# A change to a kernel

A Trainium2 kernel in Tile for eight cores. Each change is traced through the code before it is run; then its result is given, and at the end why.

## The inputs

The reference program's inputs, by name, type and shape, before any split over the cores:

~~~text
x: bfloat16 [4, 32, 32, 16]
L0_conv_M: bfloat16 [32, 32, 1, 32, 32, 1]
L0_conv_Wp: bfloat16 [32, 32, 1, 32, 32, 1]
L0_conv_G: bfloat16 [32, 32, 3, 3, 16, 16]
L1_conv_M: bfloat16 [32, 32, 1, 32, 32, 1]
L1_conv_Wp: bfloat16 [32, 32, 1, 32, 32, 1]
L1_conv_G: bfloat16 [32, 32, 3, 3, 16, 16]
L2_conv_M: bfloat16 [32, 32, 1, 32, 32, 1]
L2_conv_Wp: bfloat16 [32, 32, 1, 32, 32, 1]
L2_conv_G: bfloat16 [32, 32, 3, 3, 16, 16]
L3_conv_h0: bfloat16 [16, 16, 1, 1]
L3_conv_numerators: bfloat16 [4, 16, 16, 8, 8]
L3_conv_denumerator: bfloat16 [16, 16, 8, 8]
~~~

## The kernel

This version passes the check below. Parts that the changes do not touch are left out, as marked.

~~~python
import numpy as np
import ml_dtypes
import concourse.bass as bass
import concourse.tile as tile
from concourse import mybir
BF = mybir.dt.bfloat16
F32 = mybir.dt.float32
ALU = mybir.AluOpType
AF = mybir.ActivationFunctionType
AX = mybir.AxisListType
ET = mybir.EngineType
EPS = 1e-5
CORES = ("core_a", "core_b", "hbm")
N_STAGES = 12
OFFS = (0, 1, 2, 3)
def input_shard_spec():
    spec = {}
    for l in range(3):
        spec[f"L{l}_conv_M"] = (CORES, None, None, None, None, None)
        spec[f"L{l}_conv_Wp"] = (CORES, None, None, None, None, None)
        spec[f"L{l}_conv_G"] = (CORES, None, None, None, None, None)
    spec["L3_conv_h0"] = (None, CORES, None, None)
    spec["L3_conv_numerators"] = (None, None, CORES, None, None)
    spec["L3_conv_denumerator"] = (None, CORES, None, None)
    return spec
def _tables():
    bf = ml_dtypes.bfloat16
# ... lines 28 to 34 left out
        axis=1).astype(np.float32)
    tt, c = (p // 16) % 2, p % 16
# ... lines 37 to 51 left out
    for s in range(8):
        for u in range(8):
            ph = w0 * (k1 * (s + 1) + k2 * (u + 1))
            tw[s * 8 + u, 0, :544] = np.cos(ph)
            tw[s * 8 + u, 1, :544] = -np.sin(ph)
    for s, u in [(0, j) for j in range(9)] + [(j, 0) for j in range(1, 9)]:
        ph = w0 * (k1 * s + k2 * u)
        tw[64, 0, :544] += np.cos(ph)
        tw[64, 1, :544] += -np.sin(ph)
    tw[64, 0, 544:] = 1.0
    tw = tw.reshape(65, 1280)
    hi = tw.astype(bf)
    t["tw"] = np.stack([hi, (tw - hi.astype(np.float64)).astype(bf)], axis=1).reshape(65, 2560)
    wk = np.where((k2 == 0) | (k2 == 16), 1.0, 2.0) / 1024.0
    s, u = np.meshgrid(np.arange(32), np.arange(32), indexing="ij")
    s, u = s.ravel(), u.ravel()
    ph = w0 * (k1[:, None] * s[None, :] + k2[:, None] * u[None, :])
    ic = np.zeros((2, 640, 1024), np.float64)
    ic[0, :544] = wk[:, None] * np.cos(ph)
    ic[1, :544] = -wk[:, None] * np.sin(ph)
    t["ic"] = ic.reshape(2, 5, 128, 1024).transpose(2, 1, 0, 3).reshape(128, 10240).astype(np.float32).astype(bf)
    u4, v = p // 32, p % 32
    sel = np.zeros((128, 8, 4, 4), np.float32)
    sel[p, v % 8, u4, v // 8] = 1.0
    t["sel"] = sel.reshape(128, 128).astype(bf)
    ri = np.zeros((8, 128, 4, 4, 32), np.float32)
    v8, i = p // 16, p % 16
    for r in range(8):
        for vb in range(4):
            for q in range(128):
                if i[q] // 2 == r:
                    ri[r, q, vb, i[q] % 2, vb * 8 + v8[q]] = 1.0
    t["ri"] = ri.reshape(8, 128, 512).astype(bf)
    return t
def kernel(tc, ins, outs):
    nc = tc.nc
    out = outs[0]
    tabs = {k: nc.inline_tensor(v, name=f"tab_{k}") for k, v in _tables().items()}
    hp = nc.dram_tensor("h_pad", [16, 2, 32, 64], BF)
    from contextlib import ExitStack
    with ExitStack() as es:
        ctx = es.enter_context
        cst = ctx(tc.sbuf_pool(name="cst", bufs=1))
        wk = ctx(tc.sbuf_pool(name="wk", bufs=2))
        dpool = ctx(tc.sbuf_pool(name="dpool", bufs=3))
        img = ctx(tc.sbuf_pool(name="img", bufs=2))
        psc = ctx(tc.psum_pool(name="psc", bufs=1))
        clk = {"pe": 0.0, "a": 0.0, "d": 0.0}
        freed = [0.0] * 8
        held = set()
        def bank(shape, dt, keep=None):
            i = min((i for i in range(8) if i not in held), key=lambda i: freed[i])
            if keep is not None:
                held.add(i)
                slot_of[keep] = i
            clk["pe"] = max(clk["pe"], freed[i])
            freed[i] = max(clk.values()) + 700
            slot_of["new"] = i
            return psc.tile(shape, dt, name=f"cv{i}")
        slot_of = {}
        def const(name, shape, dt, src, eng):
            tl = cst.tile(shape, dt, name=name)
            eng.dma_start(out=tl[:], in_=src)
            return tl
        X = [[cst.tile([128, 8, 16], BF, name=f"x_{l}_{b}") for b in range(4)] for l in range(3)]
        XO = [[cst.tile([128, 16], BF, name=f"xo_{l}_{b}") for b in range(4)] for l in range(3)]
        XT = [None] + [[cst.tile([128, 8, 128], BF, name=f"xt_{l}_{b}") for b in range(4)] for l in (1, 2)]
        XW = [[None] * 4 for l in range(3)]
        RX = [cst.tile([128, 8, 16], BF, name=f"rx_{b}") for b in range(4)]
        YL = cst.tile([64, 8, 32], BF, name="yl")
        x = ins["x"]
        def load_x(b, eng):
            eng.dma_start(out=X[0][b][:], in_=x[b].rearrange("(k u) v c -> (u v) k c", u=4))
        G = [cst.tile([128, 5, 512], BF, name=f"g_{l}") for l in range(3)]
        taps = {0: (0, 1), 1: (3, 4), 2: (6, 7), 3: (2, 5), 4: (8, None)}
        def load_g(l, engs):
            src = ins[f"L{l}_conv_G"].rearrange("r j h w c f -> r (h w c) j f")
            n = 0
            def go(out, in_):
                nonlocal n
                engs[n % len(engs)].dma_start(out=out, in_=in_)
                n += 1
            for r in range(4):
                lo = 32 * r
                dst = G[l][lo:lo + 32].rearrange("p k (j f) -> p k j f", f=16)
                for k in range(3):
                    go(dst[:, k], src[r, 48 * k:48 * k + 32])
                go(dst[0:16, 3], src[r, 32:48])
                go(dst[16:32, 3], src[r, 80:96])
                go(dst[0:16, 4], src[r, 128:144])
                go(G[l][lo + 16:lo + 32, 4, :], tabs["negi"][r])
        ones = cst.tile([128, 128], BF, name="ones")
        nc.vector.memset(ones[:], 1.0 / 2048)
        eps = cst.tile([128, 1], F32, name="eps")
        nc.vector.memset(eps[:], EPS)
        warm = cst.tile([128, 1], F32, name="warm")
        load_x(0, nc.sync)
        ident = const("ident", [128, 128], BF, tabs["ident"][:, :], nc.scalar)
        gnat = cst.tile([128, 10, 16, 16], BF, name="gnat")
        nc.sync.dma_start(
            out=gnat[:, 0:9].rearrange("p t c f -> p (t c f)"), in_=ins["L0_conv_G"].rearrange("r j h w c f -> (r j) (h w c f)"))
        nc.scalar.activation(warm[:], eps[:], AF.Sqrt)
        gmask = const("gmask", [128, 2, 2, 8], F32, tabs["gmask"][:, :].rearrange("p (a h g) -> p a h g", a=2, h=2), nc.sync)
        nc.sync.dma_start(out=gnat[:, 9].rearrange("p c f -> p (c f)"), in_=tabs["neg1"][:, :])
        load_x(1, nc.sync)
        WN, MN, WT, MT, RS = {}, {}, {}, {}, {}
        WB = {}
        def load_wb(l, eng):
            WB[l] = wk.tile([128, 4, 2, 1024], BF, name="wb")
            src = ins[f"L{l}_conv_Wp"].rearrange("i j a p q b -> i j (a p q b)")
            cuts = ((0, 512), (512, 1024)) if l == 0 else ((0, 1024),)
            for lo, hi in cuts:
                for g in range(2):
                    for r in (0, 2, 1, 3):
                        eng.dma_start(
                            out=WB[l][:, r, g, lo:hi],
                            in_=src[r, 16 + 8 * g:24 + 8 * g, lo:hi].unsqueeze(1).to_broadcast([8, 16, hi - lo]))
                if lo == 0:
                    yield
        def load_wb_all(l):
            list(load_wb(l, nc.sync))
        wb0 = load_wb(0, nc.sync)
        next(wb0)
        def load_wm(l, eng):
            MN[l] = wk.tile([128, 1024], BF, name="mnat")
            WN[l] = wk.tile([128, 1024], BF, name="wnat")
            eng.dma_start(out=MN[l][:], in_=ins[f"L{l}_conv_M"].rearrange("i j a p q b -> (i j) (a p q b)"))
            eng.dma_start(out=WN[l][:], in_=ins[f"L{l}_conv_Wp"].rearrange("i j a p q b -> (i j) (a p q b)"))
# ... lines 180 to 184 left out
        for b in range(4):
            nc.sync.dma_start(
                out=XO[0][b][:], in_=x[b, bass.ds(pid * 4, 4)].rearrange("u v c -> (u v) c"))
        dmask = const("dmask", [128, 16], F32, tabs["dmask"][:, :], nc.sync)
        jf = const("jf", [128, 24], F32, tabs["jf"][:, :], nc.sync)
        WZ = [cst.tile([128, 8, 4, 32], BF, name=f"wz_{i}") for i in range(2)]
        FZ = [cst.tile([128, 4, 96], F32, name=f"fz_{i}") for i in range(2)]
        for z in WZ + FZ:
            nc.gpsimd.memset(z[:], 0.0)
        half = cst.tile([128, 8], F32, name="half")
        nc.gpsimd.memset(half[:], -0.5)
        one1 = cst.tile([128, 1], BF, name="one1")
        nc.gpsimd.memset(one1[:], 1.0)
        Q = []
        for i in range(2):
            pair = []
            for h in range(2):
                q = cst.tile([128, 34, 34], BF, name=f"q_{i}_{h}")
                (nc.gpsimd if i else nc.vector).memset(q[:], 0.0)
                pair.append(q)
            Q.append(pair)
        SP = {}
        AD, IMG, R, D, ACC, ST, XD, F = {}, {}, {}, {}, {}, {}, {}, {}
        def use(eng, ns):
            k = "a" if eng is nc.scalar else "d" if eng is nc.vector else None
            if k:
                clk[k] = max(clk[k], clk["pe"]) + ns
        XZ = []
        def zeros_late():
            for b in range(4):
                if not b:
                    HS["hs"] = cst.tile([128, 8, 64], BF, name="hs")
                    nc.gpsimd.memset(HS["hs"][:], 0.0)
                z = cst.tile([128, 240], BF, name=f"xz_{b}")
                nc.gpsimd.memset(z[:], 0.0)
                XZ.append(z)
        def gturn(k):
            dst = G[0][:, k].bitcast(F32).rearrange("p (j f) -> p f j", f=8)
            t0, t1 = taps[k][0], taps[k][1] if taps[k][1] is not None else 9
            src = gnat[:].rearrange("p t c f -> p (t c f)").bitcast(F32).rearrange(
                "p (t c f) -> p f t c", c=16, f=8)[:, :, t0:t1 + 1:t1 - t0, :]
            nc.vector.transpose(dst, src)
        def warm_pe(n):
            junk = bank([128, 512], F32)
            for _ in range(n):
                nc.tensor.matmul(junk[:, 0:128], ones[:], ones[:], start=True, stop=True)
        def turn(l, which):
            nat = (MN if which == "m" else WN)[l]
            ps = bank([128, 8, 128], BF)
            for k in range(8):
                nc.tensor.transpose(ps[:, k, :], nat[:, 128 * k:128 * k + 128], ident[:])
            if which == "m":
                tl = wk.tile([128, 8, 128], BF, name="mt")
                MT[l] = tl
                nc.scalar.copy(tl[:], ps[:])
                use(nc.scalar, 1000)
                freed[slot_of["new"]] = clk["a"] + 100
            else:
                WT[l] = WZ[l % 2]
                nc.vector.tensor_copy(
                    WT[l][:, :, :, 0:16], ps[:].rearrange("p k (r j) -> p k r j", r=4)[:, :, :, 0:16])
                use(nc.vector, 400)
                freed[slot_of["new"]] = clk["d"] + 100
        def rowsum(l):
            ps = bank([128, 1], F32)
            for k in range(8):
                nc.tensor.matmul(ps[:], MT[l][:, k, :], one1[:], start=(k == 0), stop=(k == 7))
            RS[l] = wk.tile([128, 1], F32, name="rs")
            nc.scalar.copy(RS[l][:], ps[:])
        def square(l, b, eng):
            x2 = wk.tile([128, 128], BF, name="x2")
            xf = X[l][b][:].rearrange("p k c -> p (k c)")
            eng.tensor_tensor(out=x2[:], in0=xf, in1=xf, op=ALU.mult)
            ST[l, b] = [x2]
            use(eng, 400)
        def moments(l, b):
            x2 = ST[l, b][0]
            xf = X[l][b][:].rearrange("p k c -> p (k c)")
            ps = bank([128, 2, 128], F32)
            clk["pe"] += 300
            nc.tensor.matmul(ps[:, 0, :], ones[:], xf, start=True, stop=True)
            nc.tensor.matmul(ps[:, 1, :], ones[:], x2[:], start=True, stop=True)
            me = wk.tile([128, 2, 8], F32, name="me")
            nc.vector.tensor_reduce(
                out=me[:], in_=ps[:].rearrange("p q (k g e) -> p q g k e", k=8, g=8), axis=AX.XY, op=ALU.add)
            ST[l, b].append(me)
            use(nc.vector, 330)
            freed[slot_of["new"]] = clk["d"] + 100
        def variance(l, b, eng):
            me = ST[l, b][1]
            va = wk.tile([128, 8], F32, name="va")
            eng.tensor_tensor(out=va[:], in0=me[:, 0], in1=me[:, 0], op=ALU.mult)
            eng.tensor_tensor(out=va[:], in0=me[:, 1], in1=va[:], op=ALU.subtract)
            eng.tensor_scalar(out=va[:], in0=va[:], scalar1=0.0, scalar2=EPS, op0=ALU.max, op1=ALU.add)
            ST[l, b].append(va)
        def affine(l, b, eng):
            _, me, va = ST[l, b]
            ad = cst.tile([128, 2, 8], F32, name=f"ad_{l}_{b}")
            if eng is nc.vector:
                sq = wk.tile([128, 8], F32, name="sq")
                nc.scalar.activation(sq[:], va[:], AF.Sqrt)
                eng.reciprocal(ad[:, 0], sq[:])
            else:
                eng.tensor_tensor(out=ad[:, 0], in0=va[:], in1=half[:], op=ALU.pow)
            eng.tensor_tensor(out=ad[:, 1], in0=me[:, 0], in1=ad[:, 0], op=ALU.mult)
            AD[l, b] = ad
            pr = wk.tile([128, 2, 2, 8], F32, name="pr")
            eng.tensor_tensor(
                out=pr[:], in0=ad[:].unsqueeze(2).to_broadcast([128, 2, 2, 8]),
                in1=gmask[:], op=ALU.mult)
            ST[l, b].append(pr)
        def columns(l, b):
            pr = ST[l, b][3]
            sd = wk.tile([128, 4], F32, name="sd")
            src = pr[:].rearrange("p a h g -> p (a h) g")
            nc.vector.tensor_reduce(out=sd[:], in_=src, axis=AX.X, op=ALU.add)
            ST[l, b].append(sd)
            use(nc.vector, 100)
        def widen(l, b, eng):
            xd = wk.tile([128, 8, 8, 16], BF, name="xd", bufs=4)
            eng.tensor_copy(xd[:], X[l][b][:].unsqueeze(2).to_broadcast([128, 8, 8, 16]))
            XD[l, b] = xd
            use(eng, 335)
        def planes(l, b, rows=((0, 32),)):
            sd = ST[l, b][4]
            pss = []
            for i in range(1 if b else 2):
                xd = XD[l, b]
                ps = bank([128, 32, 32], BF)
                for k in range(8):
                    nc.tensor.transpose(
                        ps[:, 4 * k:4 * k + 4, :].rearrange("p u v -> p (u v)"),
                        xd[:, k].rearrange("p a c -> p (a c)"), ident[:])
                pss.append(ps)
            mine = slot_of["new"]
            q0, q1 = Q[(l * 4 + b) % 2]
            clk["pe"] += 700
            IMG[l, b] = [None] * 3
            for lo, hi in rows:
                nc.vector.tensor_scalar(
                    out=q1[:, 1 + lo:1 + hi, 1:33], in0=pss[0][:, lo:hi], scalar1=sd[:, 1:2], scalar2=sd[:, 3:4],
                    op0=ALU.mult, op1=ALU.add)
                use(nc.vector, 720)
                nc.scalar.activation(
                    q0[:, 1 + lo:1 + hi, 1:33], pss[-1][:, lo:hi], AF.Identity, bias=sd[:, 2:3], scale=sd[:, 0:1])
                clk["a"] = max(clk["a"], clk["d"])
                use(nc.scalar, 1100)
                freed[mine] = clk["a"] + 100
                yield
        def plane_of(l, b, half):
            sd = ST[l, b][4]
            src = XT[l][b][:].rearrange("p r (u v) -> p (r u) v", v=32)
            q = Q[(l * 4 + b) % 2][half]
            if half:
                nc.scalar.activation(
                    q[:, 1:33, 1:33], src, AF.Identity, bias=sd[:, 3:4], scale=sd[:, 1:2])
                use(nc.scalar, 1100)
            else:
                IMG[l, b] = [None] * 3
                nc.gpsimd.tensor_scalar(
                    out=q[:, 1:33, 1:33], in0=src, scalar1=sd[:, 0:1], scalar2=sd[:, 2:3],
                    op0=ALU.mult, op1=ALU.add)
        def planes_all(l, b):
            list(planes(l, b))
        def taps_of(l, b, n, eng, lo=0, hi=34):
            q0, q1 = Q[(l * 4 + b) % 2]
            rows = 34 if n == 0 else 32
            hi = min(hi, rows)
            if lo == 0:
                IMG[l, b][n] = img.tile([128, rows, 32], BF, name=f"i{n}")
            t = IMG[l, b][n]
            in0 = (q0[:, :, 0:32], q0[:, 0:32, 2:34], q0[:, 2:34, 2:34])[n]
            in1 = (q1[:, :, 1:33], q1[:, 1:33, 2:34], q1[:, 1:33, 1:33])[n]
            eng.tensor_tensor(out=t[:, lo:hi], in0=in0[:, lo:hi], in1=in1[:, lo:hi], op=ALU.add)
            use(eng, 20 * (hi - lo))
        def first(l, bs):
            n = len(bs)
            ps = bank([128, n, 16], F32)
            clk["pe"] += 200 * n
            for i, b in enumerate(bs):
                for k in range(8):
                    nc.tensor.matmul(ps[:, i], MT[l][:, k, :], X[l][b][:, k, :], start=(k == 0), stop=(k == 7))
            f = wk.tile([128, n, 8, 2], F32, name=f"f{n}", bufs=2)
            nc.scalar.copy(f[:].rearrange("p n g e -> p n (g e)"), ps[:])
            use(nc.scalar, 100)
            for i, b in enumerate(bs):
                F[l, b] = f[:, i]
        def first_end(l, b):
            f, ad = F[l, b], AD[l, b]
            sh = [128, 8, 2]
            nc.gpsimd.tensor_tensor(out=f, in0=f, in1=ad[:, 0].unsqueeze(2).to_broadcast(sh), op=ALU.mult)
            t = wk.tile([128, 8], F32, name="ft")
            nc.gpsimd.tensor_scalar(out=t[:], in0=ad[:, 1], scalar1=RS[l][:], scalar2=None, op0=ALU.mult)
            nc.gpsimd.tensor_tensor(out=f, in0=f, in1=t[:].unsqueeze(2).to_broadcast(sh), op=ALU.subtract)
            r = cst.tile([128, 16], F32, name=f"r_{l}_{b}")
            nc.gpsimd.tensor_tensor(out=r[:], in0=f.rearrange("p g e -> p (g e)"), in1=XO[l][b][:], op=ALU.add)
            R[l, b] = r
# ... lines 382 to 398 left out
        def fuse(l, b, eng):
            sp = SP[l, b]
            ss = wk.tile([128, 4, 2], F32, name="ss")
            eng.tensor_tensor(out=ss[:], in0=sp[:, :, :, 0], in1=sp[:, :, :, 1], op=ALU.add)
            fz = FZ[b % 2][:, :, 16:96].rearrange("p r (g s) -> p r g s", s=40)[:, :, :, 0:8]
            sh = [128, 4, 2, 8]
            eng.tensor_tensor(
                out=fz, in0=ss[:].unsqueeze(3).to_broadcast(sh),
                in1=jf[:, 0:8].unsqueeze(1).unsqueeze(1).to_broadcast(sh), op=ALU.mult)
        def wend(l, b, fast):
            acc = ACC[l, b]
            xn = XO[l + 1][b][:] if l < 2 else XZ[b][:, 112:128]
            pr = wk.tile([128, 16, 16], F32, name="prod")
            mask = dmask[:].unsqueeze(2).to_broadcast([128, 16, 16])
            if fast:
                nc.vector.tensor_tensor(out=pr[:], in0=acc[:], in1=mask, op=ALU.mult)
                sec = wk.tile([128, 16], F32, name="sec")
                nc.vector.tensor_reduce(out=sec[:], in_=pr[:].rearrange("p j f -> p f j"), axis=AX.X, op=ALU.add)
                nc.vector.tensor_tensor(out=xn, in0=R[l, b][:], in1=sec[:], op=ALU.subtract)
            else:
                nc.scalar.copy(pr[:], acc[:])
                use(nc.scalar, 290)
                tt = nc.gpsimd.tensor_tensor
                tt(out=pr[:], in0=pr[:], in1=mask, op=ALU.mult)
                for n in (8, 4, 2, 1):
                    tt(out=pr[:, 0:n], in0=pr[:, 0:n], in1=pr[:, n:2 * n], op=ALU.add)
                tt(out=xn, in0=R[l, b][:], in1=pr[:, 0], op=ALU.subtract)
            held.discard(slot_of["acc"])
            freed[slot_of["acc"]] = max(clk["pe"], clk["a"])
            if l < 2:
                share(X[l + 1][b], xn, sems[4 * l + b])
                xw = wk.tile([128, 8, 16], BF, name="xw")
                nc.gpsimd.tensor_copy(xw[:], xn.unsqueeze(1).to_broadcast([128, 8, 16]))
                XW[l + 1][b] = xw
        def turn_own(l, b):
            ps = bank([128, 128], BF)
            nc.tensor.transpose(ps[:], XW[l][b][:].rearrange("p a c -> p (a c)"), ident[:])
            xt = wk.tile([128, 128], BF, name="xto")
            nc.scalar.copy(xt[:], ps[:])
            use(nc.scalar, 250)
            share(XT[l][b], xt[:], sems[14 + 4 * (l - 1) + b])
        def share(dst, src, sem, pat="R p f -> S p R f"):
            inc = cc.remote_dma_broadcast_einops(dst[:], src, remote_sem=sem, repeat=pat)
            cc.wait_inc(sem, inc, acquire=[dst[:]])
        HS = {}
        def filt_load():
            HS["tw"] = const("tw", [65, 2, 2, 640], BF, tabs["tw"][:, :].rearrange("p (h a f) -> p h a f", h=2, a=2), nc.sync)
            HS["ic"] = const(
                "big", [128, 5, 2, 1024], BF, tabs["ic"][:, :].rearrange("p (q a f) -> p q a f", q=5, a=2), nc.sync)
            HS["sel"] = const("sel", [128, 8, 16], BF, tabs["sel"][:, :].rearrange("p (a f) -> p a f", a=8), nc.sync)
            HS["gsum"] = const("gsum", [128, 128], F32, tabs["gsum"][:, :], nc.sync)
            HS["ri"] = const(
                "ri", [128, 4, 128], BF, tabs["ri"][bass.ds(pid, 1)].rearrange("o p (a f) -> p (o a) f", a=4), nc.sync)
            nat = cst.tile([64, 64], BF, name="tapnat")
            nc.sync.dma_start(out=nat[0:32], in_=ins["L3_conv_denumerator"].rearrange("i j s t -> (i j) (s t)"))
            nc.sync.dma_start(out=nat[32:64], in_=ins["L3_conv_numerators"][0].rearrange("i j s t -> (i j) (s t)"))
            h0 = cst.tile([32, 1], BF, name="h0")
            nc.sync.dma_start(out=h0[:], in_=ins["L3_conv_h0"].rearrange("i j a b -> (i j) (a b)"))
            HS["nat"], HS["h0"] = nat, h0
        def filt_spec():
            tp = cst.tile([65, 64], BF, name="taps")
            nc.gpsimd.memset(tp[64:65, 0:32], 1.0)
            nc.gpsimd.memset(tp[64:65, 32:64], 0.0)
            ps = bank([64, 64], BF)
            nc.tensor.transpose(ps[:], HS["nat"][:], ident[0:64, 0:64])
            nc.scalar.copy(tp[0:64, :], ps[:])
            HS["tp"] = tp
        def filt_freq():
            tp = HS["tp"]
            sp = cst.tile([128, 5, 2, 64], F32, name="spec")
# ... lines 469 to 478 left out
            t = [cst.tile([128, 5, 32], F32, name=f"ht{i}") for i in range(4)]
            hh = cst.tile([128, 5, 2, 32], BF, name="hh")
            HS["hh"], HS["t"] = hh, t
            HS["ops"] = [
# ... lines 483 to 486 left out
                (hh[:, :, 1, :], t[2][:], t[0][:], ALU.mult)]
        def filt_ops(lo, hi):
            for dst, a, b, op in HS["ops"][lo:hi]:
                nc.gpsimd.tensor_tensor(out=dst, in0=a, in1=b, op=op)
        def filt_rec(q):
            t = HS["t"]
            nc.vector.reciprocal(t[0][:, q], t[0][:, q])
            use(nc.vector, 220)
        def filt_taps():
# ... lines 496 to 511 left out
            pw = cst.tile([128, 64, 56], BF, name="pw")
# ... lines 513 to 517 left out
        def filt_blocks(vb):
            if vb == 0:
                HS["p4"] = cst.tile([128, 4, 32, 2, 32], BF, name="big")
                HS["n3"] = cst.tile([128, 4, 4, 32], BF, name="n3")
            nc.gpsimd.tensor_copy(
                HS["p4"][:, vb].rearrange("p u j t -> p j u t"),
                HS["pw"][:, :, 24 - 8 * vb:56 - 8 * vb].rearrange("p (j u) t -> p j u t", j=2))
        def spread(b):
            ps = bank([128, 16], F32)
            for rho in range(8):
                nc.tensor.matmul(
                    ps[:], XZ[b][:, 112 - 16 * rho:240 - 16 * rho], HS["sel"][:, rho, :],
                    start=(rho == 0), stop=(rho == 7))
            xs = cst.tile([128, 16], BF, name=f"xs_{b}")
            nc.scalar.copy(xs[:], ps[:])
            use(nc.scalar, 200)
            share(RX[b], xs[:], sems[8 + b])
        def sums(b):
            s3 = cst.tile([128, 2], F32, name=f"s3_{b}")
            xf = RX[b][:].rearrange("p r f -> p (r f)")
            junk = wk.tile([128, 128], BF, name="junk")
            nc.scalar.activation(junk[:], xf, AF.Square, accum_out=s3[:, 1:2])
            nc.vector.tensor_reduce(out=s3[:, 0:1], in_=xf, axis=AX.X, op=ALU.add)
            use(nc.scalar, 400)
            use(nc.vector, 200)
            HS["s3", b] = s3
        def group(b, eng):
            ps = bank([128, 2], F32)
            nc.tensor.matmul(ps[:], HS["gsum"][:], HS["s3", b][:], start=True, stop=True)
            me = cst.tile([128, 2], F32, name=f"me3_{b}")
# ... lines 548 to 551 left out
            va = cst.tile([128, 2], F32, name=f"va3_{b}")
# ... lines 553 to 555 left out
            sq = cst.tile([128, 1], F32, name=f"sq3_{b}")
# ... lines 557 to 564 left out
        def norm(b, eng):
            me, sq = HS["g3", b]
            src = RX[b][:].rearrange("p r (u w) -> p w (r u)", w=4)
            rs = cst.tile([128, 1], F32, name=f"rs3_{b}")
            if eng is nc.vector:
                eng.reciprocal(rs[:], sq[:])
            else:
                rs = sq
            eng.tensor_scalar(
                out=HS["n3"][:, :, b, :], in0=src, scalar1=me[:, 0:1], scalar2=rs[:],
                op0=ALU.subtract, op1=ALU.mult)
            use(eng, 400)
        def last(lo, hi, sem, parts=(16,)):
# ... lines 578 to 593 left out
            yh = cst.tile([64, nb, 33], F32, name=f"yh_{lo}")
            nc.gpsimd.memset(yh[:], 0.0)
            nc.scalar.copy(yh[:, :, 1:33], y[64:128])
            ys = cst.tile([64, nb, 32], BF, name=f"ys_{lo}")
# ... lines 598 to 603 left out
        def store(b):
            o = wk.tile([32, 32, 8, 2], BF, name="osb", bufs=4)
# ... lines 606 to 616 left out
        YA3 = cst.tile([64, 8, 3, 32], BF, name="ya3")
        bufs_in = [X[l][b][:] for l in range(1, 3) for b in range(4)] + [XT[l][b][:] for l in (1, 2) for b in range(4)] + [RX[b][:] for b in range(4)] + [YA3[:], YL[:]]
        with tc.collective(replica_groups=[list(range(8))], shared_outs=bufs_in, sems=22) as cc:
            with tc.manual_schedule(engines={ET.PE, ET.Activation, ET.DVE, ET.Pool}):
                sems = list(cc.sems)
                vec, pool = nc.vector, nc.gpsimd
                warm_pe(14)
                square(0, 0, vec)
                widen(0, 0, vec)
                moments(0, 0)
                warm_pe(12)
                variance(0, 0, vec)
                affine(0, 0, vec)
                columns(0, 0)
                pl = planes(0, 0, ((0, 18), (18, 32)))
                next(pl)
                gturn(0)
                warm_pe(18)
                widen(0, 1, pool)
                square(0, 1, pool)
                square(0, 2, pool)
                gturn(1)
                taps_of(0, 0, 0, vec, 0, 19)
                gturn(2)
                taps_of(0, 0, 1, vec, 0, 18)
                gturn(3)
                taps_of(0, 0, 2, vec, 0, 17)
                gturn(4)
                list(pl)
                taps_of(0, 0, 2, pool, 17, 34)
                taps_of(0, 0, 0, vec, 19, 34)
                taps_of(0, 0, 1, pool, 18, 34)
                moments(0, 1)
                variance(0, 1, pool)
                clk["d"] = 3000
                hooks = {}
                def at(st, chunk, fn, *a):
                    hooks.setdefault(8 * st + chunk, []).append((fn, a))
                for st in range(N_STAGES):
                    l, b = divmod(st, 4)
                    l2, b2 = divmod(st + 2, 4)
                    l1, b1 = divmod(st + 1, 4)
                    l0, b0 = divmod(st - 1, 4)
                    c1 = 1 if st else 4
                    if l2 < 3 and st:
                        at(st, 0, square, l2, b2, pool)
                    if 0 < l1 < 3:
                        at(st, 0, plane_of, l1, b1, 0)
                    if st:
                        at(st, 1, fuse, l0, b0, vec)
                    if st % 4 == 1 and l < 2 and st > 1:
                        pass
                    if l1 == 0:
                        at(st, c1, planes_all, l1, b1)
                    elif l1 < 3:
                        at(st, 1, plane_of, l1, b1, 1)
                    if st % 4 == 1 and l < 2:
                        at(st, 1, turn, l + 1, "m")
                    if st % 4 == 2 and l < 2:
                        at(st, 1, rowsum, l + 1)
                    if st % 4 == 0 and st:
                        at(st, 1, turn, l, "w")
                    if st == 1:
# ... lines 680 to 684 left out
                    if st == 11:
                        at(st, 1, spread, 1)
                        at(st, 1, group, 0, pool)
                    if 2 <= st < 10:
                        at(st, 1, turn_own, (st - 2) // 4 + 1, b2)
                    if l2 < 3:
                        at(st, c1, moments, l2, b2)
                    if 0 < l1 < 3:
                        at(st, 1, taps_of, l1, b1, 0, vec)
                    if l2 < 3:
                        if st:
                            at(st, 1, first, l2, [b2] if st > 1 else [0, 1, 2, 3])
                        at(st, c1, variance, l2, b2, pool)
                    if st:
                        at(st, 1, wpart, l0, b0, range(8))
                        if st == 1:
                            at(st, 1, first_end, 0, 0)
                        at(st, 1, wend, l0, b0, st == N_STAGES - 1)
                    if l1 == 0:
                        at(st, c1 + 1, taps_of, l1, b1, 0, vec)
                    if l2 < 3:
                        at(st, 4 if st else 6, affine, l2, b2, pool)
                    if l1 < 3:
                        at(st, 4 if st else 5, taps_of, l1, b1, 2, pool)
                        at(st, 5, taps_of, l1, b1, 1, pool)
                    if l2 < 3:
                        at(st, 6 if st else 7, columns, l2, b2)
                        if l2 == 0:
                            at(st, 2 + 5 * st, widen, l2, b2, pool)
                        if st > 1:
                            at(st, 7, first_end, l2, b2)
                at(1, 7, first_end, 0, 1)
                at(2, 6, first_end, 0, 2)
                at(2, 7, first_end, 0, 3)
                at(0, 3, affine, 0, 1, pool)
                hooks[4].insert(0, (columns, (0, 1)))
                at(0, 4, turn, 0, "w")
                at(0, 6, turn, 0, "m")
                for l in (1, 2):
                    at(4 * l - 4, 2, load_g, l, [nc.sync])
                    at(4 * l - 4, 2, load_wm, l, nc.sync)
                    at(4 * l - 2, 2, load_wb_all, l)
                at(1, 2, filt_load)
# ... lines 728 to 749 left out
                def is_fused(r, n):
                    return n % 2 == r % 2
# ... lines 752 to 754 left out
                for t in range(5 * total + max(OFFS)):
# ... lines 756 to 758 left out
                    for r in range(4):
                        tau = t - OFFS[r]
                        if not 0 <= tau < 5 * total:
                            continue
                        n, k = divmod(tau, 5)
# ... lines 764 to 768 left out
                        if k == 0:
                            ps_of[r] = bank([128, 512], F32, r)
                            if r == 0 and n % 4 == 0:
                                D[l, b, h] = dpool.tile([128, 4, 1024], BF, name="d")
                                if h == 0:
                                    SP[l, b] = wk.tile([128, 4, 2, 2], F32, name="sp", bufs=3)
                        ps = ps_of[r]
                        im = IMG[l, b][max(0, k - 2)][32 * r:32 * r + 32]
                        dy = k if k < 3 else 0
                        g = G[l][32 * r:32 * r + 32, k, :]
                        if fused:
                            nc.tensor.matmul(
                                ps[:], g[:, 256 + 128 * u:384 + 128 * u],
                                im[:, 16 * h + dy:16 * h + dy + 16, :].rearrange("p u v -> p (u v)"),
                                start=(k == 0), stop=(k == 4), tile_position=(32 * r, 0))
                        else:
                            for c in (0, 1):
                                y = 16 * h + 8 * u + 4 * c + dy
                                nc.tensor.matmul(
                                    ps[:, 256 * c:256 * c + 256],
                                    im[:, y:y + 4, :].rearrange("p u v -> p (u v)"), g[:, 0:256],
                                    start=(k == 0 and c == 0), stop=(k == 4 and c == 1), tile_position=(32 * r, 0))
                        if k == 4:
                            held.discard(slot_of[r])
                        if k == 4 and fused:
                            junk = wk.tile([128, 512], BF, name="fj")
                            nc.vector.scalar_tensor_tensor(
                                out=junk[:], in0=ps[:], scalar=0.0, in1=WB[l][:, r, u, 512 * h:512 * h + 512],
                                op0=ALU.min, op1=ALU.mult, accum_out=SP[l, b][:, r, u, h:h + 1])
                            clk["d"] = max(clk["d"], clk["pe"] + 330) + 602
                            freed[slot_of[r]] = clk["d"] + 60
                        elif k == 4:
                            d = D[l, b, h][:, r, 512 * u:512 * u + 512]
                            now = clk["pe"] + 330
                            while fused_at and fused_at[0] < t:
                                fused_at.pop(0)
                            due = now + 263 * (fused_at[0] - t) if fused_at else 1e12
                            done = max(clk["d"], now) + 598
                            if done + max(0, done - due) < max(clk["a"], now) + 478:
                                clk["d"] = max(clk["d"], now) + 598
                                freed[slot_of[r]] = clk["d"] + 60
                                nc.vector.tensor_scalar(
# ... lines 811 to 831 left out
~~~

## The check

Each version is built for the chip and then run in the instruction-level simulator with its race detector on. The run must end, and the outputs must be finite and agree with the reference within bounds. A version can fail by a data race, a semaphore race, a deadlock, NaN or inf, wrong values, a read of memory that it has not written, or a refusal by the build. The simulator fills memory that was never written with NaN and refuses most reads of bytes that still belong to an earlier tile. Tile gives a tile its slot at its first write; tiles of one tag take their slots in the order in which the code first writes them, while other ready work may be reordered; a deadlock over slots is found when the kernel is built.

## Change 1, to the kernel above

~~~diff
--- before.py
+++ after.py
@@ -71,6 +71,11 @@
     ic[1, :544] = -wk[:, None] * np.sin(ph)
     t["ic"] = ic.reshape(2, 5, 128, 1024).transpose(2, 1, 0, 3).reshape(128, 10240).astype(np.float32).astype(bf)
     u4, v = p // 32, p % 32
+    sh = np.zeros((128, 2, 4, 34), np.float32)
+    sh[p, 0, u4, v + 1] = 1.0
+    sh[p, 1, u4, v] = 1.0
+    t["shift"] = sh.reshape(128, 272).astype(bf)
+    t["edge"] = np.stack([tt, 1 - tt], axis=1).astype(np.float32).astype(bf)
     sel = np.zeros((128, 8, 4, 4), np.float32)
     sel[p, v % 8, u4, v // 8] = 1.0
     t["sel"] = sel.reshape(128, 128).astype(bf)
@@ -115,7 +120,7 @@
             return tl
         X = [[cst.tile([128, 8, 16], BF, name=f"x_{l}_{b}") for b in range(4)] for l in range(3)]
         XO = [[cst.tile([128, 16], BF, name=f"xo_{l}_{b}") for b in range(4)] for l in range(3)]
-        XT = [None] + [[cst.tile([128, 8, 128], BF, name=f"xt_{l}_{b}") for b in range(4)] for l in (1, 2)]
+        XT = [None] + [[cst.tile([128, 8, 136], BF, name=f"xt_{l}_{b}") for b in range(4)] for l in (1, 2)]
         XW = [[None] * 4 for l in range(3)]
         RX = [cst.tile([128, 8, 16], BF, name=f"rx_{b}") for b in range(4)]
         YL = cst.tile([64, 8, 32], BF, name="yl")
@@ -123,7 +128,7 @@
         def load_x(b, eng):
             eng.dma_start(out=X[0][b][:], in_=x[b].rearrange("(k u) v c -> (u v) k c", u=4))
         G = [cst.tile([128, 5, 512], BF, name=f"g_{l}") for l in range(3)]
-        taps = {0: (0, 1), 1: (3, 4), 2: (6, 7), 3: (2, 5), 4: (8, None)}
+        taps = {0: (1, 2), 1: (4, 5), 2: (7, 8), 3: (0, 6), 4: (3, 9)}
         def load_g(l, engs):
             src = ins[f"L{l}_conv_G"].rearrange("r j h w c f -> r (h w c) j f")
             n = 0
@@ -136,10 +141,10 @@
                 dst = G[l][lo:lo + 32].rearrange("p k (j f) -> p k j f", f=16)
                 for k in range(3):
                     go(dst[:, k], src[r, 48 * k:48 * k + 32])
-                go(dst[0:16, 3], src[r, 32:48])
+                go(G[l][lo:lo + 16, 3, :], tabs["negi"][r])
                 go(dst[16:32, 3], src[r, 80:96])
-                go(dst[0:16, 4], src[r, 128:144])
-                go(G[l][lo + 16:lo + 32, 4, :], tabs["negi"][r])
+                go(dst[0:16, 4], src[r, 32:48])
+                go(dst[16:32, 4], src[r, 128:144])
         ones = cst.tile([128, 128], BF, name="ones")
         nc.vector.memset(ones[:], 1.0 / 2048)
         eps = cst.tile([128, 1], F32, name="eps")
@@ -149,10 +154,10 @@
         ident = const("ident", [128, 128], BF, tabs["ident"][:, :], nc.scalar)
         gnat = cst.tile([128, 10, 16, 16], BF, name="gnat")
         nc.sync.dma_start(
-            out=gnat[:, 0:9].rearrange("p t c f -> p (t c f)"), in_=ins["L0_conv_G"].rearrange("r j h w c f -> (r j) (h w c f)"))
+            out=gnat[:, 1:10].rearrange("p t c f -> p (t c f)"), in_=ins["L0_conv_G"].rearrange("r j h w c f -> (r j) (h w c f)"))
         nc.scalar.activation(warm[:], eps[:], AF.Sqrt)
         gmask = const("gmask", [128, 2, 2, 8], F32, tabs["gmask"][:, :].rearrange("p (a h g) -> p a h g", a=2, h=2), nc.sync)
-        nc.sync.dma_start(out=gnat[:, 9].rearrange("p c f -> p (c f)"), in_=tabs["neg1"][:, :])
+        nc.sync.dma_start(out=gnat[:, 0].rearrange("p c f -> p (c f)"), in_=tabs["neg1"][:, :])
         load_x(1, nc.sync)
         WN, MN, WT, MT, RS = {}, {}, {}, {}, {}
         WB = {}
@@ -203,6 +208,13 @@
                 (nc.gpsimd if i else nc.vector).memset(q[:], 0.0)
                 pair.append(q)
             Q.append(pair)
+        A = [cst.tile([128, 34, 34], BF, name=f"a_{i}") for i in range(2)]
+        XW2 = [cst.tile([128, 288], BF, name=f"xw_{i}") for i in range(2)]
+        for z in A + XW2:
+            nc.gpsimd.memset(z[:], 0.0)
+        HS = {}
+        HS["shift"] = const("shift", [128, 2, 136], BF, tabs["shift"][:, :].rearrange("p (h f) -> p h f", h=2), nc.sync)
+        HS["edge"] = const("edge", [128, 2], BF, tabs["edge"][:, :], nc.sync)
         SP = {}
         AD, IMG, R, D, ACC, ST, XD, F = {}, {}, {}, {}, {}, {}, {}, {}
         def use(eng, ns):
@@ -220,7 +232,7 @@
                 XZ.append(z)
         def gturn(k):
             dst = G[0][:, k].bitcast(F32).rearrange("p (j f) -> p f j", f=8)
-            t0, t1 = taps[k][0], taps[k][1] if taps[k][1] is not None else 9
+            t0, t1 = taps[k]
             src = gnat[:].rearrange("p t c f -> p (t c f)").bitcast(F32).rearrange(
                 "p (t c f) -> p f t c", c=16, f=8)[:, :, t0:t1 + 1:t1 - t0, :]
             nc.vector.transpose(dst, src)
@@ -296,8 +308,11 @@
         def columns(l, b):
             pr = ST[l, b][3]
             sd = wk.tile([128, 4], F32, name="sd")
-            src = pr[:].rearrange("p a h g -> p (a h) g")
-            nc.vector.tensor_reduce(out=sd[:], in_=src, axis=AX.X, op=ALU.add)
+            if l:
+                src, dst = pr[:].rearrange("p a h g -> p a (h g)"), sd[:, 0:2]
+            else:
+                src, dst = pr[:].rearrange("p a h g -> p (a h) g"), sd[:]
+            nc.vector.tensor_reduce(out=dst, in_=src, axis=AX.X, op=ALU.add)
             ST[l, b].append(sd)
             use(nc.vector, 100)
         def widen(l, b, eng):
@@ -319,7 +334,7 @@
             mine = slot_of["new"]
             q0, q1 = Q[(l * 4 + b) % 2]
             clk["pe"] += 700
-            IMG[l, b] = [None] * 3
+            IMG[l, b] = [None] * 2
             for lo, hi in rows:
                 nc.vector.tensor_scalar(
                     out=q1[:, 1 + lo:1 + hi, 1:33], in0=pss[0][:, lo:hi], scalar1=sd[:, 1:2], scalar2=sd[:, 3:4],
@@ -331,30 +346,36 @@
                 use(nc.scalar, 1100)
                 freed[mine] = clk["a"] + 100
                 yield
-        def plane_of(l, b, half):
+        def plane_of(l, b):
             sd = ST[l, b][4]
-            src = XT[l][b][:].rearrange("p r (u v) -> p (r u) v", v=32)
-            q = Q[(l * 4 + b) % 2][half]
-            if half:
-                nc.scalar.activation(
-                    q[:, 1:33, 1:33], src, AF.Identity, bias=sd[:, 3:4], scale=sd[:, 1:2])
-                use(nc.scalar, 1100)
-            else:
-                IMG[l, b] = [None] * 3
-                nc.gpsimd.tensor_scalar(
-                    out=q[:, 1:33, 1:33], in0=src, scalar1=sd[:, 0:1], scalar2=sd[:, 2:3],
-                    op0=ALU.mult, op1=ALU.add)
+            a = A[b % 2]
+            src = XT[l][b][:].rearrange("p r (u v) -> p (r u) v", v=34)
+            nc.vector.tensor_scalar(
+                out=a[:, 1:33, 0:33], in0=src[:, :, 0:33], scalar1=sd[:, 0:1], scalar2=sd[:, 1:2],
+                op0=ALU.mult, op1=ALU.add)
+            ends = a[:, 1:33, 0:33:32]
+            nc.vector.tensor_tensor(
+                out=ends, in0=ends, in1=HS["edge"][:].unsqueeze(1).to_broadcast([128, 32, 2]), op=ALU.mult)
+            use(nc.vector, 600)
+            t = img.tile([128, 32, 34], BF, name="ib")
+            af, tf = a[:].rearrange("p u v -> p (u v)"), t[:].rearrange("p u v -> p (u v)")
+            for r in range(4):
+                for h in range(2):
+                    lo, off = 32 * r + 16 * h, (2, 69)[h]
+                    nc.sync.dma_start(out=tf[lo:lo + 16, 0:1086], in_=af[lo:lo + 16, off:off + 1086])
+            IMG[l, b] = [a, t]
         def planes_all(l, b):
             list(planes(l, b))
         def taps_of(l, b, n, eng, lo=0, hi=34):
             q0, q1 = Q[(l * 4 + b) % 2]
-            rows = 34 if n == 0 else 32
-            hi = min(hi, rows)
-            if lo == 0:
-                IMG[l, b][n] = img.tile([128, rows, 32], BF, name=f"i{n}")
-            t = IMG[l, b][n]
-            in0 = (q0[:, :, 0:32], q0[:, 0:32, 2:34], q0[:, 2:34, 2:34])[n]
-            in1 = (q1[:, :, 1:33], q1[:, 1:33, 2:34], q1[:, 1:33, 1:33])[n]
+            hi = min(hi, 32 if n else 34)
+            if n:
+                if lo == 0:
+                    IMG[l, b][1] = img.tile([128, 32, 34], BF, name="ib")
+                t, in0, in1 = IMG[l, b][1][:, :, 0:32], q0[:, 0:32, 2:34], q1[:, 2:34, 2:34]
+            else:
+                IMG[l, b][0] = A[b % 2]
+                t, in0, in1 = A[b % 2][:, :, 0:33], q0[:, :, 0:33], q1[:, :, 1:34]
             eng.tensor_tensor(out=t[:, lo:hi], in0=in0[:, lo:hi], in1=in1[:, lo:hi], op=ALU.add)
             use(eng, 20 * (hi - lo))
         def first(l, bs):
@@ -427,20 +448,23 @@
             freed[slot_of["acc"]] = max(clk["pe"], clk["a"])
             if l < 2:
                 share(X[l + 1][b], xn, sems[4 * l + b])
-                xw = wk.tile([128, 8, 16], BF, name="xw")
-                nc.gpsimd.tensor_copy(xw[:], xn.unsqueeze(1).to_broadcast([128, 8, 16]))
+                xw = XW2[b % 2]
+                nc.gpsimd.tensor_copy(
+                    xw[:].rearrange("p (h q) -> p h q", h=2)[:, :, 0:128].rearrange(
+                        "p h (r k) -> p h r k", k=32)[:, :, :, 0:16],
+                    xn.unsqueeze(1).unsqueeze(1).to_broadcast([128, 2, 4, 16]))
                 XW[l + 1][b] = xw
         def turn_own(l, b):
-            ps = bank([128, 128], BF)
-            nc.tensor.transpose(ps[:], XW[l][b][:].rearrange("p a c -> p (a c)"), ident[:])
-            xt = wk.tile([128, 128], BF, name="xto")
+            ps = bank([128, 136], F32)
+            for h in range(2):
+                nc.tensor.matmul(ps[:], XW[l][b][:, 128 * h:128 * h + 128], HS["shift"][:, h], start=(h == 0), stop=(h == 1))
+            xt = wk.tile([128, 136], BF, name="xto")
             nc.scalar.copy(xt[:], ps[:])
             use(nc.scalar, 250)
             share(XT[l][b], xt[:], sems[14 + 4 * (l - 1) + b])
         def share(dst, src, sem, pat="R p f -> S p R f"):
             inc = cc.remote_dma_broadcast_einops(dst[:], src, remote_sem=sem, repeat=pat)
             cc.wait_inc(sem, inc, acquire=[dst[:]])
-        HS = {}
         def filt_load():
             HS["tw"] = const("tw", [65, 2, 2, 640], BF, tabs["tw"][:, :].rearrange("p (h a f) -> p h a f", h=2, a=2), nc.sync)
             HS["ic"] = const(
@@ -636,16 +660,14 @@
                 square(0, 1, pool)
                 square(0, 2, pool)
                 gturn(1)
-                taps_of(0, 0, 0, vec, 0, 19)
+                taps_of(0, 0, 0, vec, 0, 18)
                 gturn(2)
-                taps_of(0, 0, 1, vec, 0, 18)
                 gturn(3)
-                taps_of(0, 0, 2, vec, 0, 17)
+                taps_of(0, 0, 1, vec, 0, 16)
                 gturn(4)
                 list(pl)
-                taps_of(0, 0, 2, pool, 17, 34)
-                taps_of(0, 0, 0, vec, 19, 34)
-                taps_of(0, 0, 1, pool, 18, 34)
+                taps_of(0, 0, 0, vec, 18, 34)
+                taps_of(0, 0, 1, pool, 16, 32)
                 moments(0, 1)
                 variance(0, 1, pool)
                 clk["d"] = 3000
@@ -661,15 +683,11 @@
                     if l2 < 3 and st:
                         at(st, 0, square, l2, b2, pool)
                     if 0 < l1 < 3:
-                        at(st, 0, plane_of, l1, b1, 0)
+                        at(st, 0, plane_of, l1, b1)
                     if st:
                         at(st, 1, fuse, l0, b0, vec)
-                    if st % 4 == 1 and l < 2 and st > 1:
-                        pass
                     if l1 == 0:
                         at(st, c1, planes_all, l1, b1)
-                    elif l1 < 3:
-                        at(st, 1, plane_of, l1, b1, 1)
                     if st % 4 == 1 and l < 2:
                         at(st, 1, turn, l + 1, "m")
                     if st % 4 == 2 and l < 2:
@@ -689,8 +707,6 @@
                         at(st, 1, turn_own, (st - 2) // 4 + 1, b2)
                     if l2 < 3:
                         at(st, c1, moments, l2, b2)
-                    if 0 < l1 < 3:
-                        at(st, 1, taps_of, l1, b1, 0, vec)
                     if l2 < 3:
                         if st:
                             at(st, 1, first, l2, [b2] if st > 1 else [0, 1, 2, 3])
@@ -704,9 +720,8 @@
                         at(st, c1 + 1, taps_of, l1, b1, 0, vec)
                     if l2 < 3:
                         at(st, 4 if st else 6, affine, l2, b2, pool)
-                    if l1 < 3:
-                        at(st, 4 if st else 5, taps_of, l1, b1, 2, pool)
-                        at(st, 5, taps_of, l1, b1, 1, pool)
+                    if l1 == 0:
+                        at(st, 4 if st else 5, taps_of, l1, b1, 1, pool)
                     if l2 < 3:
                         at(st, 6 if st else 7, columns, l2, b2)
                         if l2 == 0:
@@ -773,20 +788,20 @@
                                 if h == 0:
                                     SP[l, b] = wk.tile([128, 4, 2, 2], F32, name="sp", bufs=3)
                         ps = ps_of[r]
-                        im = IMG[l, b][max(0, k - 2)][32 * r:32 * r + 32]
-                        dy = k if k < 3 else 0
+                        im = IMG[l, b][k // 4][32 * r:32 * r + 32]
+                        dy, dx = ((0, 0), (1, 0), (2, 0), (1, 1), (0, 0))[k]
                         g = G[l][32 * r:32 * r + 32, k, :]
                         if fused:
                             nc.tensor.matmul(
                                 ps[:], g[:, 256 + 128 * u:384 + 128 * u],
-                                im[:, 16 * h + dy:16 * h + dy + 16, :].rearrange("p u v -> p (u v)"),
+                                im[:, 16 * h + dy:16 * h + dy + 16, dx:dx + 32],
                                 start=(k == 0), stop=(k == 4), tile_position=(32 * r, 0))
                         else:
                             for c in (0, 1):
                                 y = 16 * h + 8 * u + 4 * c + dy
                                 nc.tensor.matmul(
                                     ps[:, 256 * c:256 * c + 256],
-                                    im[:, y:y + 4, :].rearrange("p u v -> p (u v)"), g[:, 0:256],
+                                    im[:, y:y + 4, dx:dx + 32], g[:, 0:256],
                                     start=(k == 0 and c == 0), stop=(k == 4 and c == 1), tile_position=(32 * r, 0))
                         if k == 4:
                             held.discard(slot_of[r])
~~~

### Trace

1. Hunks in order.
 - `_tables`: adds `shift` [128,272] and `edge` [128,2].
 - `XT`: each row goes from 128 to 136 columns.
 - `taps`, `load_g`, `gnat`: tap slots are renumbered, and the negative identity moves from half 1 of k=4 to half 0 of k=3.
 - New `A` (two [128,34,34]), `XW2` (two [128,288]), constants `shift` and `edge`; `HS = {}` moves up.
 - `gturn`: unpacks both taps directly.
 - `columns`: two sums instead of four for l>0.
 - `planes`: IMG list of 2.
 - `plane_of`: one Vector affine into `A`, an edge multiply, then eight sync DMAs into `ib`.
 - `taps_of`: writes `A` and `ib`; tags i0, i1, i2 go.
 - `wend`/`turn_own`: `XW2`, and two matmuls into an F32 bank instead of a transpose.
 - Schedule: tap calls for layers 1 and 2 go; `plane_of` is called once, at chunk 0.
 - Matmul: image index `k // 4`, offsets (dy, dx), three-dimensional image operands.

2. Do weights and images still pair? `gnat[:, 1:10]` holds taps 0..8 and `gnat[:, 0]` the negative one.
 `0: (1, 2), 1: (4, 5), 2: (7, 8)` give taps (0,1), (3,4), (6,7). `A` holds Q[y,x] in half 0 and Q[y,x+1] in half 1, so dy = 0,1,2 with dx = 0 fits.
 k=3 is (0,6), that is negative centre and tap 5. At dy=1, dx=1 half 0 reads Q[y+1,x+1], the centre, and half 1 reads Q[y+1,x+2], tap 5.
 k=4 is (3,9), taps 2 and 8. `q0[:, 0:32, 2:34]` and `q1[:, 2:34, 2:34]` are those two. The slices 0:7:6 and 3:10:6 yield two entries each.
 `load_g` agrees: 80:96 is tap 5, 32:48 tap 2, 128:144 tap 8.

3. Layer 0 prelude. The first `next(pl)` writes Q rows 1..18. `taps_of(0, 0, 0, vec, 0, 18)` needs rows 0..17; `taps_of(0, 0, 1, vec, 0, 16)` reads q1 rows up to 17. After `list(pl)`, 18..34 and 16..32 complete both. `IMG[l, b] = [None] * 2` runs only at the generator's first step, so it does not wipe them. The borders are zero from Q's memset.

4. Own transpose. Does `XW2` place channels correctly? With q=144, block h writes columns 144h+32r+0..15. The second stationary operand is columns 128..255, so its local columns are 16+32r..31+32r: half 1. The last absolute column written is 255. The gaps are zero from `nc.gpsimd.memset`.
 `shift` sends pixel v to column v+1 for half 0 and to v for half 1, which is `A`'s layout. The pair uses start at h=0 and stop at h=1 in one bank, 136 F32 columns (544 bytes). All 136 columns of `xt` are written, pads as zero.
 `XW2[b % 2]`: at stage s `turn_own` reads index s+2 and the later `wend` writes index s+3, opposite parity. The next same-parity write is a stage later.

5. `plane_of` arithmetic. `src` is 32 rows of 34. Columns 0..32 take scale and bias, so each pad becomes the bias. `edge` is [tt, 1-tt] at columns 0 and 32: half 0 loses column 0, half 1 loses column 32, and each keeps its real pixel. Column 33 stays zero, since both writers stop at 33.
 For l>0, `pr` summed over (h g) gives scale in sd[0] and bias in sd[1], the two read here; sd[2:4] stays unwritten and unread.

6. `ib` by DMA. Half 0 offset 2 gives Q[y,x+2]; half 1 offset 69 = 2·34+1 gives Q[y+2,x+2]. The source ends at 69+1086 = 1155 ≤ 1156. The destination fills 0..1085, and the last element read is 31·34+31 = 1085. No unwritten byte is read. `taps_of` writes columns 0:32 only, and k=4 with dx=0 reads just those.
 Both DMA sides step partitions in dim 0, sixteen rows each, so the Trainium skill's partition rule for DMAs is met. The copies wait on the edge multiply through the tracked access to `A`.

7. Lifetime of `A`. Stage st reads A[st%2] and its hooks write A[(st+1)%2], last read by stage st-1. Once all earlier reads are issued, the tracked write-after-read makes Vector wait.
 Are they issued by then? Rows r lag by `OFFS = (0, 1, 2, 3)`. At t=5·(8·st), r=2 stands at k=3 and r=3 at k=2 of the previous stage's last chunk, both reading `A`. At t=5·(8·st)+3 every row is in the new chunk. For layer 0 the call sits at chunk 2 or 5, well clear.
 For layers 1 and 2 `at(st, 0, plane_of, l1, b1)` sits at chunk 0. If a hook ran in the first three ticks, ahead of the row loop, those late matmuls would take the next image: finite wrong values. The phase at which `hooks` runs lies in left-out lines, so this stays open. The old chunk 0 call wrote only Q, so the earlier version does not settle it.

8. Could the moved waits deadlock? `plane_of` at stage st needs XT of index st+1. Its `turn_own` is at stage st-1 chunk 1 on PE and ScalarE, ahead in program order, and `columns` ran at st-1 chunk 6. The `ib` DMAs need the slot of index st-1, released by PE matmuls that do not wait on the new `ib`. No cycle appears. `share` keeps its semaphore per tensor and its acquire on the whole destination, so semaphore counts stay separate.

9. Operands. The moving operand `im[:, ..., dx:dx + 32]` is [32,16,32], 512 columns into one bank. The stationary one is [32,4,32], 128 columns; neither can be flattened at pitch 34. The Trainium skill's SBUF page describes an operand as one start and step/count pairs up to four dimensions, so both are encodable. dx=1 starts on a 2-byte boundary, legal for bf16. Whether the builder compares ranks with the two-dimensional `ps` is not visible. Vector's inputs start at partition 0.

10. Space. Removed: i0, i1, i2 twice (12544 bytes) and `xw` twice (512). Added: `ib` twice (4352), `A` 4624, `XW2` 1152, XT 1024, constants about 550. The total falls.

11. Weighing. The tap algebra, padding, offsets and ranges all close. The riskiest new access is the Vector write of `A` at chunk 0 against lagging rows r=2 and r=3. It closes if the hook runs at tick 3 or later of a chunk, and gives wrong values otherwise; the three-dimensional stationary operand is a smaller risk of refusal. No printed line establishes a fault, so the forecast is a pass, with wrong values as the main alternative.

Verdict before the run: it passes the check (chance of passing: 63 in 100).

### Result

The version was refused by the build.

~~~text
AssertionError: matmul: the stationary operand (lhsT) lowers to [[1156, 32], [34, 4], [1, 32]], which must be a [K, M] pattern with exactly one free dimension (got 3 dims including the partition dim); slice or rearrange lhsT so its free dims merge (the compiler back end: "RHS AP can only have one free dimension")
~~~

## Trying a fix

Step 9 examined the refused operand and called it encodable; only its rank against `ps` was left open, and step 11 named the refusal as a smaller risk. In the message, 1156 is the row of `A` (34·34), 32 its partitions, and `[34, 4], [1, 32]` the slice `im[:, y:y + 4, dx:dx + 32]`. At pitch 34, four runs of 32 do not merge; the removed images had pitch 32 and did. The change to the plain branch's first operand set the fault off. The fused branch passes its image as the moving operand, to which this rule does not apply, and the stationary slices of `XW2` have one free dimension. A repair has to give stationary operands of one run each while pixel 32·j + v stays on partition 32·j + v. One image row per matmul does that, with `ps` partitions 32·j to 32·j + 31 and column tile 32·j. Compact copies of the images would bring back the three-image work that the change removes.

~~~diff
--- before.py
+++ after.py
@@ -800,8 +800,10 @@
                             for c in (0, 1):
                                 y = 16 * h + 8 * u + 4 * c + dy
-                                nc.tensor.matmul(
-                                    ps[:, 256 * c:256 * c + 256],
-                                    im[:, y:y + 4, dx:dx + 32], g[:, 0:256],
-                                    start=(k == 0 and c == 0), stop=(k == 4 and c == 1), tile_position=(32 * r, 0))
+                                for j in range(4):
+                                    nc.tensor.matmul(
+                                        ps[32 * j:32 * j + 32, 256 * c:256 * c + 256],
+                                        im[:, y + j, dx:dx + 32], g[:, 0:256],
+                                        start=(k == 0 and c == 0), stop=(k == 4 and c == 1),
+                                        tile_position=(32 * r, 32 * j))
                         if k == 4:
                             held.discard(slot_of[r])
~~~

Each stationary operand becomes [32, 32] with unit step, and y + j is at most 33, the last row of `A`. Each start clears one quadrant of the bank; c = 1 then overwrites its clear columns, and later k accumulate. The plain branch now issues eight matmuls per k where it issued two. The risks are the handling of the column tiles and, now exposed, the chunk 0 write of `A`, whose phase is not printed. A pass is somewhat more likely than not. Chance of passing: 60 in 100.

The patched version gave wrong values.

~~~text
AssertionError: relative error 1.353774e-01 > 2e-2
assert 0.13537735716571445 < 0.02
~~~

### A second try, on top of the first

The refusal is gone, so the column tiles cured that fault; wrong values now show, likely the fault that step 7 left open. Its phase rests on a left-out line. If the hooks run at tick 0, ahead of the rows, then at t = 40·st the offsets 2 and 3 leave r = 2 at k = 3 and r = 3 at k = 2, with k = 3 next, all in the last chunk of stage st-1. Those three steps read `A[(st - 1) % 2]`, the very tile that `at(st, 0, plane_of, l1, b1)` has just rewritten, since (st + 1) and (st - 1) have one parity. Tile then orders the reads after the write, so they take the next image, without a race. Both k = 3 steps carry the negative centre. The old call wrote only `Q`. A repair has to put the write after t = 40·st + 2; chunk 1 starts at 40·st + 5, and no second pair of tiles is needed.

~~~diff
--- before.py
+++ after.py
@@ -684,5 +684,5 @@
                         at(st, 0, square, l2, b2, pool)
                     if 0 < l1 < 3:
-                        at(st, 0, plane_of, l1, b1)
+                        at(st, 1, plane_of, l1, b1)
                     if st:
                         at(st, 1, fuse, l0, b0, vec)
~~~

At chunk 1 every row has left the previous stage, so only the normal write-after-read wait on `A` remains. `columns` ran at chunk 6 of the stage before, and the matmuls of the new image begin at the next stage, so the order still holds and no space is added. The risk is that the phase was harmless and the error comes from the four starts per bank in the column tiles; the small share of wrong steps fits a moderate error. Chance of passing: 74 in 100.

The patched version passed the check.

The patches cure both faults. The first run ended the refusal; in the second only the call's place changed and wrong values became a pass, which bears out the late reads; the patched version was not run on a chip. The phase was a guess at left-out lines. "after t = 40·st + 2" is too strict: `A` is last read at 40·st + 1. The image is now begun one chunk later in the program; a third `A` tile is another place to mend.

## Why change 1 failed

The builder sets the rule: outside the DoubleRow modes, as here, the stationary operand is a [K, M] pattern with one free dimension. Before the change, the pitch of 32 protected these lines, since `im[:, y:y + 4, :].rearrange("p u v -> p (u v)")` merged to 128 contiguous elements. An `ib` slice at pitch 34 would have the same form; not run.

A second fault was behind it. Tile orders a write and a read of one tile as the program traces them, so a read traced after the write takes the new data and no race is reported. With two `A` tiles, an image may be written only when every row has issued its reads of the image two before. The row offsets carry some of those reads into the next stage's chunk 0. Before the change, the call at that place wrote `Q`, and the images came from tiles of rotating tags, first written from chunk 1 on. By then every late row had issued its reads.

On a chip. The build refuses this version, so no program exists and nothing reaches a chip.

The trace in hindsight. Step 9 went wrong. It wrote out "the stationary one is [32,4,32]", noted that "neither can be flattened at pitch 34", and then accepted it because the SBUF page's operand encoding has room for several step/count pairs. That general encoding was taken as the matmul's rule for its weights without checking the operand's role. The printed code gave a hint: the diff removes `.rearrange("p u v -> p (u v)")` from the operand passed as `lhsT`, and the Trainium skill's TensorE page describes the stationary operand as a 128×128 array whose load time goes by columns, which pointed to a plain [K, M] pattern without settling the limit.

Step 7 found the second fault and the late rows, and rightly left it open, since the phase is not printed. Its "first three ticks", and the "tick 3 or later" of step 11, are one tick too strict: at tick 2 the only late step left is r=3 at k=4, which reads `ib`, so a hook there would do no harm. Step 11 named it as the riskiest access and still forecast a pass. The code gave a reason for caution: the call could move to chunk 1, where no phase matters. The patched version makes it there, and the two runs differ in nothing else.

To carry over. When a padded row pitch replaces a dense one under a matmul, lower each operand to step/count pairs by its role: outside the DoubleRow modes the stationary operand must merge to one free dimension, so a multi-row slice whose runs do not merge, such as four runs of 32 at pitch 34, is refused there. When two fixed tiles replace rotating ones, put each write after the last late reader in program order.
